# Attention output projection moved from fp32 to three-term float32r matmuls, with the rounding and remainder work spread over ScalarE, GpSimd and VectorE

A Trainium2 kernel in raw Bass, reviewed for correctness before it was run.

## The reference

~~~python
import numpy as np
import jax
import jax.numpy as jnp
def _softmax(x, axis=-1):
    return jax.nn.softmax(x, axis=axis)
def _gelu(x):
    return jax.nn.gelu(x, approximate=True)
def _silu(x):
    return jax.nn.silu(x)
def _sigmoid(x):
    return jax.nn.sigmoid(x)
def _layernorm(x, axis=-1, eps=1e-05):
    m = jnp.mean(x, axis=axis, keepdims=True)
    v = jnp.var(x, axis=axis, keepdims=True)
    return (x - m) / jnp.sqrt(v + eps)
def _scatter_add(tgt, idx, src, axis=0):
    return tgt.at[idx].add(src)
def _segment_sum(src, seg, n):
    return jax.ops.segment_sum(src, seg, n)
kernel_name = 'mk_xattn_ffn_d1_seqx_r8_60aa10'
def setup_inputs(seed: int=0):
    np.random.seed(seed)
    _w = jnp.asarray
    def _rec_inputs():
        import jax
        import jax.numpy as jnp
        _rk = jax.random.key(seed)
        x = -0.0003929 + 0.9999 * jax.random.normal(jax.random.fold_in(_rk, 1), (32, 64, 256), jnp.float32)
        _lenS = 64 - jax.random.randint(jax.random.fold_in(_rk, 7), (32,), 0, max(1, 64 // 4) + 1, jnp.int32)
        _lenS2 = 64 - jax.random.randint(jax.random.fold_in(_rk, 8), (32,), 0, max(1, 64 // 4) + 1, jnp.int32)
        _ctx_2048P = jax.random.normal(jax.random.fold_in(_rk, 11), (32, 16, 256), jnp.float32)
        _ctx_2048c = jax.random.dirichlet(jax.random.fold_in(_rk, 511), 0.3 * jnp.ones((16,), jnp.float32), (32, 64))
        _ctx_2048t = jnp.einsum('bsk,bkd->bsd', _ctx_2048c, _ctx_2048P)
        _ctx_2048t = _ctx_2048t * jax.lax.rsqrt(jnp.mean(jnp.square(_ctx_2048t)) + 1e-12) * 0.953939
        ctx_2048 = -0.000514642 + 1.00011 * (_ctx_2048t + 0.3 * jax.random.normal(jax.random.fold_in(_rk, 611), (32, 64, 256), jnp.float32))
        _validS = jnp.arange(64)[None, :] < _lenS[:, None]
        _validS2 = jnp.arange(64)[None, :] < _lenS2[:, None]
        _causal = jnp.tril(jnp.ones((64, 64), dtype=bool))
        mask_BxS2_ik0 = jnp.where(jnp.broadcast_to(_validS2[:, :], (32, 64)), 0, 1).astype(jnp.int32)
        return (x, ctx_2048, mask_BxS2_ik0)
    x, ctx_2048, mask_BxS2_ik0 = _rec_inputs()
    def _L0_xattn_setup():
        import jax, jax.numpy as jnp
        import numpy as np
        import math
        H = 256
        NH = 16
        HD = H // NH
        EPS_LN = 1e-05
        RES_SCALE_MAX = 0.3
        def _nan_clean(x, lim=10000.0):
            return jnp.nan_to_num(x, nan=0.0, posinf=lim, neginf=-lim)
        key = jax.random.key(seed)
        ks = jax.random.split(key, 12)
        B, S, T = (4, 256, 32)
        std = 1.0 / math.sqrt(H)
        return {'hidden_states': jax.random.normal(ks[0], (B, S, H), jnp.float32), 'audio_tokens': jax.random.normal(ks[1], (B, T, H), jnp.float32), 'attention_mask': jax.random.randint(ks[2], (B, T), 0, 2, jnp.int32), 'Wq': jax.random.normal(ks[3], (H, H), jnp.float32) * std, 'bq': jnp.zeros((H,), jnp.float32), 'Wk': jax.random.normal(ks[4], (H, H), jnp.float32) * std, 'bk': jnp.zeros((H,), jnp.float32), 'Wv': jax.random.normal(ks[5], (H, H), jnp.float32) * std, 'bv': jnp.zeros((H,), jnp.float32), 'Wo': jax.random.normal(ks[6], (H, H), jnp.float32) * std, 'bo': jnp.zeros((H,), jnp.float32), 'ln_gamma': jnp.ones((H,), jnp.float32), 'ln_beta': jnp.zeros((H,), jnp.float32), 'residual_scale': jnp.float32(0.05)}
    _L0_xattn_all = _L0_xattn_setup()
    _L0_xattn_in = {k: v for k, v in _L0_xattn_all.items() if k in ('Wq', 'bq', 'Wk', 'bk', 'Wv', 'bv', 'Wo', 'bo', 'ln_gamma', 'ln_beta', 'residual_scale')}
    del _L0_xattn_all
    def _L0_ffn_setup():
        import jax, jax.numpy as jnp
        import numpy as np
        NUM_EXPERTS = 8
        TOP_K = 2
        IN_DIM = 256
        BOT_DIM = 64
        BATCH, SEQ = (4, 256)
        def _gelu(x):
            return jax.nn.gelu(x, approximate=False)
        key = jax.random.key(seed)
        ks = jax.random.split(key, 8)
        scale_d = 1.0 / np.sqrt(IN_DIM)
        scale_b = 1.0 / np.sqrt(BOT_DIM)
        return {'hidden_states': jax.random.normal(ks[0], (BATCH, SEQ, IN_DIM), jnp.float32), 'gate_w': jax.random.normal(ks[1], (NUM_EXPERTS, IN_DIM), jnp.float32) * scale_d, 'wd': jax.random.normal(ks[2], (NUM_EXPERTS, BOT_DIM, IN_DIM), jnp.float32) * scale_d, 'bd': jnp.zeros((NUM_EXPERTS, BOT_DIM), jnp.float32), 'wu': jax.random.normal(ks[3], (NUM_EXPERTS, IN_DIM, BOT_DIM), jnp.float32) * scale_b * 0.02, 'bu': jnp.zeros((NUM_EXPERTS, IN_DIM), jnp.float32), 'ws_d': jax.random.normal(ks[4], (BOT_DIM, IN_DIM), jnp.float32) * scale_d, 'bs_d': jnp.zeros((BOT_DIM,), jnp.float32), 'ws_u': jax.random.normal(ks[5], (IN_DIM, BOT_DIM), jnp.float32) * scale_b * 0.02, 'bs_u': jnp.zeros((IN_DIM,), jnp.float32)}
    _L0_ffn_all = _L0_ffn_setup()
    _L0_ffn_in = {k: v for k, v in _L0_ffn_all.items() if k in ('gate_w', 'wd', 'bd', 'wu', 'bu', 'ws_d', 'bs_d', 'ws_u', 'bs_u')}
    del _L0_ffn_all
    return {'x': x, 'ctx_2048': ctx_2048, 'mask_BxS2_ik0': mask_BxS2_ik0, 'L0_xattn_Wq': _L0_xattn_in['Wq'], 'L0_xattn_bq': _L0_xattn_in['bq'], 'L0_xattn_Wk': _L0_xattn_in['Wk'], 'L0_xattn_bk': _L0_xattn_in['bk'], 'L0_xattn_Wv': _L0_xattn_in['Wv'], 'L0_xattn_bv': _L0_xattn_in['bv'], 'L0_xattn_Wo': _L0_xattn_in['Wo'], 'L0_xattn_bo': _L0_xattn_in['bo'], 'L0_xattn_ln_gamma': _L0_xattn_in['ln_gamma'], 'L0_xattn_ln_beta': _L0_xattn_in['ln_beta'], 'L0_xattn_residual_scale': _L0_xattn_in['residual_scale'], 'L0_ffn_gate_w': _L0_ffn_in['gate_w'], 'L0_ffn_wd': _L0_ffn_in['wd'], 'L0_ffn_bd': _L0_ffn_in['bd'], 'L0_ffn_wu': _L0_ffn_in['wu'], 'L0_ffn_bu': _L0_ffn_in['bu'], 'L0_ffn_ws_d': _L0_ffn_in['ws_d'], 'L0_ffn_bs_d': _L0_ffn_in['bs_d'], 'L0_ffn_ws_u': _L0_ffn_in['ws_u'], 'L0_ffn_bs_u': _L0_ffn_in['bs_u']}
def reference(x, ctx_2048, mask_BxS2_ik0, L0_xattn_Wq, L0_xattn_bq, L0_xattn_Wk, L0_xattn_bk, L0_xattn_Wv, L0_xattn_bv, L0_xattn_Wo, L0_xattn_bo, L0_xattn_ln_gamma, L0_xattn_ln_beta, L0_xattn_residual_scale, L0_ffn_gate_w, L0_ffn_wd, L0_ffn_bd, L0_ffn_wu, L0_ffn_bu, L0_ffn_ws_d, L0_ffn_bs_d, L0_ffn_ws_u, L0_ffn_bs_u):
    import jax
    import jax.numpy as jnp
    def _L0_xattn_ref(hidden_states, audio_tokens, attention_mask, Wq, bq, Wk, bk, Wv, bv, Wo, bo, ln_gamma, ln_beta, residual_scale):
        import jax, jax.numpy as jnp
        import numpy as np
        import math
        H = 256
        NH = 16
        HD = H // NH
        EPS_LN = 1e-05
        RES_SCALE_MAX = 0.3
        def _nan_clean(x, lim=10000.0):
            return jnp.nan_to_num(x, nan=0.0, posinf=lim, neginf=-lim)
        B, S, _ = hidden_states.shape
        T = audio_tokens.shape[1]
        hs = _nan_clean(hidden_states).astype(jnp.float32)
        at = _nan_clean(audio_tokens).astype(jnp.float32)
        def proj(x, W, b, L):
            y = x @ W.T + b
            return y.reshape(B, L, NH, HD).transpose(0, 2, 1, 3)
        q = _nan_clean(proj(hs, Wq, bq, S))
        k = _nan_clean(proj(at, Wk, bk, T))
        v = _nan_clean(proj(at, Wv, bv, T))
        scale = max(math.sqrt(HD), 1e-08)
        scores = jnp.einsum('bhsd,bhtd->bhst', q, k) / scale
        scores = jnp.clip(scores, -50.0, 50.0)
        scores = jnp.nan_to_num(scores, nan=0.0, posinf=50.0, neginf=-50.0)
        attend = (attention_mask.astype(jnp.float32) > 0.5)[:, None, None, :]
        scores = jnp.where(attend, scores, -10000.0)
        scores = jnp.clip(scores, -50.0, 50.0)
        probs = jax.nn.softmax(scores, axis=-1)
        probs = jnp.nan_to_num(probs, nan=0.0, posinf=1.0, neginf=0.0)
        probs = probs / (probs.sum(axis=-1, keepdims=True) + 1e-08)
        ctx = jnp.einsum('bhst,bhtd->bhsd', probs, v)
        ctx = ctx.transpose(0, 2, 1, 3).reshape(B, S, H)
        delta = _nan_clean(ctx @ Wo.T + bo)
        rs = jnp.clip(residual_scale, 0.0, RES_SCALE_MAX)
        delta = rs * delta
        mu = delta.mean(axis=-1, keepdims=True)
        var = jnp.mean((delta - mu) ** 2, axis=-1, keepdims=True)
        delta = (delta - mu) / jnp.sqrt(var + EPS_LN) * ln_gamma + ln_beta
        return delta
    def _L0_ffn_ref(hidden_states, gate_w, wd, bd, wu, bu, ws_d, bs_d, ws_u, bs_u):
        import jax, jax.numpy as jnp
        import numpy as np
        NUM_EXPERTS = 8
        TOP_K = 2
        IN_DIM = 256
        BOT_DIM = 64
        BATCH, SEQ = (4, 256)
        def _gelu(x):
            return jax.nn.gelu(x, approximate=False)
        B, S, D = hidden_states.shape
        x = hidden_states.reshape(-1, D)
        T = x.shape[0]
        logits = x @ gate_w.T
        probs = jax.nn.softmax(logits.astype(jnp.float32), axis=-1)
        rw, sel = jax.lax.top_k(probs, TOP_K)
        rw = rw / rw.sum(axis=-1, keepdims=True)
        rw = rw.astype(x.dtype)
        combine = jnp.zeros((T, NUM_EXPERTS), x.dtype).at[jnp.arange(T)[:, None], sel].add(rw)
        down = jnp.einsum('td,ebd->teb', x, wd) + bd[None]
        h = _gelu(down) * combine[:, :, None]
        expert_out = jnp.einsum('teb,edb->td', h, wu) + combine @ bu
        shared = _gelu(x @ ws_d.T + bs_d) @ ws_u.T + bs_u
        out = (expert_out + shared).reshape(B, S, D)
        return out
    x = x + _L0_xattn_ref(_layernorm(x, axis=-1), ctx_2048, mask_BxS2_ik0, L0_xattn_Wq, L0_xattn_bq, L0_xattn_Wk, L0_xattn_bk, L0_xattn_Wv, L0_xattn_bv, L0_xattn_Wo, L0_xattn_bo, L0_xattn_ln_gamma, L0_xattn_ln_beta, L0_xattn_residual_scale)
    x = x + _L0_ffn_ref(_layernorm(x, axis=-1), L0_ffn_gate_w, L0_ffn_wd, L0_ffn_bd, L0_ffn_wu, L0_ffn_bu, L0_ffn_ws_d, L0_ffn_bs_d, L0_ffn_ws_u, L0_ffn_bs_u)
    return x
_drawn_inputs = setup_inputs
def setup_inputs(seed=0):
    import zlib
    import numpy as np
    out = dict(_drawn_inputs(seed))
    spreads = {'L0_xattn_bq': (0.0, 0.1),
     'L0_xattn_bk': (0.0, 0.8),
     'L0_xattn_bv': (0.0, 0.1),
     'L0_xattn_bo': (0.0, 0.1),
     'L0_xattn_ln_gamma': (1.0, 0.2),
     'L0_xattn_ln_beta': (0.0, 0.1),
     'L0_ffn_bd': (0.0, 0.8),
     'L0_ffn_bu': (0.0, 0.1),
     'L0_ffn_bs_d': (0.0, 0.8),
     'L0_ffn_bs_u': (0.0, 0.1)}
    factors = {'L0_ffn_wd': 8.0, 'L0_ffn_wu': 8.0, 'L0_ffn_ws_d': 6.846, 'L0_ffn_ws_u': 6.072}
    for name, (base, spread) in spreads.items():
        noise = np.random.default_rng([zlib.crc32(name.encode()), seed]).standard_normal(out[name].shape)
        drawn = base * np.exp(spread * noise) if base else spread * noise
        out[name] = jnp.asarray(drawn.astype(out[name].dtype))
    for name, factor in factors.items():
        out[name] = (out[name] * factor).astype(out[name].dtype)
    return out
~~~

## The kernel before

This version passed the check below.

Parts that the change does not touch are left out, as marked.

~~~python
import numpy as np
import concourse.bass as bass
from concourse import mybir
from contextlib import ExitStack
B, S, H = 32, 64, 256
NH, HD = 16, 16
NE, BOT = 8, 64
TOK = B * S
P = 128
KT = H // P
CH = 256
NCH = TOK // CH
TPC = CH // P
BPC = CH // S
GR = 2 * CH
NG = TOK // GR
TPG = GR // P
PAIRS = NH // 2
PPH = PAIRS // KT
PM = NE * BOT // P
SG = BOT + NE
POOL_CHUNKS = (4, 6)
POOL_M = 2
NP = 3
ONES = BOT + NP * NE
LN_EPS = 1e-5
SUM_EPS = 1e-8
SCORE_SCALE = 1.0 / float(np.sqrt(HD))
E_HI = float(np.exp(50.0))
E_LO = float(np.exp(-50.0))
RES_MAX = 0.3
C_BQ, C_BK, C_BV, C_BD, C_BS, C_N = 0, KT, 2 * KT, 3 * KT, 3 * KT + PM, 3 * KT + PM + 1
def xattn_moe(nc, x, ctx_t, mask_t, wq, wk, wv, wo, bo, gamma, beta, rscale, vecs,
              wdn, wsg, wup, w5, ident_d, sel_d, out):
    f32, f32r, bf16 = mybir.dt.float32, mybir.dt.float32r, mybir.dt.bfloat16
    ALU = mybir.AluOpType
    ACT = mybir.ActivationFunctionType
    es = ExitStack()
    with es:
        def sb(name, shape, dt=f32):
            return es.enter_context(nc.sbuf_tensor(name, shape, dt))
        def sem(name):
            return es.enter_context(nc.semaphore(name))
        wq_sb, wk_sb, wo_sb = sb("wq_sb", [P, KT, H]), sb("wk_sb", [P, KT, H]), sb("wo_sb", [P, KT, H])
        wv_sb = sb("wv_sb", [P, KT, H])
        wk_hi, wk_lo = sb("wk_hi", [P, KT, H], f32r), sb("wk_lo", [P, KT, H], f32r)
        wv_hi, wv_lo = sb("wv_hi", [P, KT, H], f32r), sb("wv_lo", [P, KT, H], f32r)
        bo_sb, gamma_sb, beta_sb = sb("bo_sb", [P, H]), sb("gamma_sb", [P, H]), sb("beta_sb", [P, H])
        vec_sb = sb("vec_sb", [P, C_N])
        wdn_sb = sb("wdn_sb", [P, KT, NE * BOT])
        wsg_sb = sb("wsg_sb", [P, KT, SG])
        wdn_hi, wdn_lo = sb("wdn_hi", [P, KT, NE * BOT], f32r), sb("wdn_lo", [P, KT, NE * BOT], f32r)
        wsg_hi, wsg_lo = sb("wsg_hi", [P, KT, SG], f32r), sb("wsg_lo", [P, KT, SG], f32r)
        wup_sb = sb("wup_sb", [P, PM, H])
        wup_hi, wup_lo = sb("wup_hi", [P, PM, H], f32r), sb("wup_lo", [P, PM, H], f32r)
        w5_sb = sb("w5_sb", [ONES + 1, H])
        wobv_sb = sb("wobv_sb", [P, H])
        sel_f, sel_sb = sb("sel_f", [NP * NE, PM, P]), sb("sel_sb", [NP * NE, PM, P], bf16)
        ident_h = sb("ident_h", [P, P], bf16)
# ... lines 60 to 69 left out
        y_sb = sb("y_sb", [P, NCH * TPC * H])
        ctx_sb = sb("ctx_sb", [P, KT, CH])
        ctx_hi, ctx_lo = sb("ctx_hi", [P, KT, CH], f32r), sb("ctx_lo", [P, KT, CH], f32r)
        st1, mv1 = sb("st1", [P, TPC, 6]), sb("mv1", [P, TPC, 2])
        ve1, rstd1 = sb("ve1", [P, TPC]), sb("rstd1", [P, TPC])
        nm1, nmr1 = sb("nm1", [P, TPC]), sb("nmr1", [P, TPC])
        h_sb = sb("h_sb", [P, TPC, H])
        ht_sb = sb("ht_sb", [P, KT, CH])
        kt_sb = sb("kt_sb", [P, KT, BPC, 2, S])
        qbd = sb("qbd", [P, 2, KT, PPH, CH])
        vbd = sb("vbd", [P, BPC, PAIRS, 2, HD])
        e_sb = sb("e_sb", [P, 2, PAIRS * S])
        p_sb = sb("p_sb", [P, BPC, KT, PPH, S])
        rden = sb("rden", [P, KT * CH])
        ctxn = sb("ctxn", [P, KT, CH])
        u_sb = sb("u_sb", [P, TPC, H])
        sto, mvo = sb("sto", [P, TPC, 6]), sb("mvo", [P, TPC, 2])
        veo, pwo = sb("veo", [P, TPC]), sb("pwo", [P, TPC])
        mean_o, coef_d = sb("mean_o", [P, NCH * TPC]), sb("coef_d", [P, NCH * TPC])
        st2, mv2 = sb("st2", [P, TPC, 6]), sb("mv2", [P, TPC, 2])
        ve2, nm2 = sb("ve2", [P, TPC]), sb("nm2", [P, TPC])
        rstd2, nmr2 = sb("rstd2", [P, NCH * TPC]), sb("nmr2", [P, NCH * TPC])
        h2_sb = sb("h2_sb", [P, TPG, H])
        h2t_hi, h2t_lo = sb("h2t_hi", [P, 2, KT, GR], f32r), sb("h2t_lo", [P, 2, KT, GR], f32r)
        g_sb, gc_sb = sb("g_sb", [P, PM, GR]), sb("gc_sb", [P, PM, GR])
        gc_hi, gc_lo = sb("gc_hi", [P, PM, GR], f32r), sb("gc_lo", [P, PM, GR], f32r)
        hs_sb = sb("hs_sb", [P, 2, GR])
        lg_sb = sb("lg_sb", [SG, GR])
# ... lines 98 to 106 left out
        banks = [es.enter_context(nc.psum_tensor(f"bank{n}", [P, 512], f32)) for n in range(8)]
        b_t, b_q, b_k, b_s, b_pv, b_den, b_o = (banks[0], banks[1], banks[2], banks[3:5], banks[5],
                                                banks[6], banks[7])
        b_q0 = (banks[6], banks[5])
        b_t2, b_sg, b_gt, b_d, b_bc = banks[0], banks[1], banks[2], banks[3:5], banks[5:7]
        b_bc_of = [(*b_bc, *b_d)] * (NG - 1) + [(*b_bc, b_sg, b_bc[0])]
        b_u = (banks[7], banks[0])
        b_ct = b_gt[0:NP * NE, 0:GR // 2].bitcast(bf16)
        b_lt = b_gt[:, GR // 2:GR // 2 + TPG * NE]
        x0_in, x1_in, x23_in, xr_in = sem("x0_in"), sem("x1_in"), sem("x23_in"), sem("xr_in")
        ident_in, wq_in, wk_in, wv_in, vec_in = (sem("ident_in"), sem("wq_in"), sem("wk_in"),
                                                 sem("wv_in"), sem("vec_in"))
        mask_in, attn_w_in, ffn_w_in = sem("mask_in"), sem("attn_w_in"), sem("ffn_w_in")
        bk_par_ready, q0_ready, k0_ready = sem("bk_par_ready"), sem("q0_ready"), sem("k0_ready")
        ctx_in, stored = sem("ctx_in"), sem("stored")
        ctx_hi_ready, ctx_lo_ready, wkv_split = sem("ctx_hi_ready"), sem("ctx_lo_ready"), sem("wkv_split")
        q0_zeros = sem("q0_zeros")
        zeros_set, pool_const, ones_set, hs_ones, vbd_zeros, cap_set, rs_set = (
            sem("zeros_set"), sem("pool_const"), sem("ones_set"), sem("hs_ones"), sem("vbd_zeros"), sem("cap_set"),
            sem("rs_set"))
        stats1_raw, stats1, p_ve1, p_pw1, coef1 = (sem("stats1_raw"), sem("stats1"), sem("p_ve1"),
                                                   sem("p_pw1"), sem("coef1"))
        p_nm1, p_nm2, mvo_free = sem("p_nm1"), sem("p_nm2"), sem("mvo_free")
        bias_psum, bias_ready = sem("bias_psum"), sem("bias_ready")
        h_ready, t_psum, ht_ready = sem("h_ready"), sem("t_psum"), sem("ht_ready")
        q_psum, k_psum, v_psum = sem("q_psum"), sem("k_psum"), sem("v_psum")
        q_psum0 = (sem("q_psum0_a"), sem("q_psum0_b"))
        qt_ready, kt_ready, vbd_ready = sem("qt_ready"), sem("kt_ready"), sem("vbd_ready")
        s_psum, e_ready, p_ready = sem("s_psum"), sem("e_ready"), sem("p_ready")
        den_psum, rden_ready, ctxn_ready, o_psum = (sem("den_psum"), sem("rden_ready"),
                                                    sem("ctxn_ready"), sem("o_psum"))
        t_ready, statso_raw, statso = sem("t_ready"), sem("statso_raw"), sem("statso")
        p_veo, p_pwo, xb_ready, coef_o = sem("p_veo"), sem("p_pwo"), sem("xb_ready"), sem("coef_o")
# ... lines 140 to 207 left out
        def _(pe):
            def matmul(o, w, m, first=True, last=True):
                return nc.tensor.matmul(o, w, m, start=first, stop=last)
            def transpose_h(c):
# ... lines 212 to 218 left out
            def project(dst, w, m_sb, done_sem):
# ... lines 220 to 223 left out
                done.then_inc(done_sem, 1)
            def values(c, first=False):
                if not first:
                    pe.wait_ge(qt_ready, c)
                for g in range(BPC // 2):
                    o, keys_of = b_q[:, g * H:(g + 1) * H], slice(g * P, (g + 1) * P)
                    for k in range(KT):
                        if first:
                            done = matmul(o, ctx_sb[:, k, keys_of], wv_sb[:, k, :], k == 0, k == KT - 1)
                        else:
                            matmul(o, ctx_hi[:, k, keys_of], wv_hi[:, k, :], k == 0, False)
                            matmul(o, ctx_hi[:, k, keys_of], wv_lo[:, k, :], False, False)
                            done = matmul(o, ctx_lo[:, k, keys_of], wv_hi[:, k, :], False, k == KT - 1)
                done.then_inc(v_psum, 1)
            def scores(b, slot):
# ... lines 239 to 242 left out
                done.then_inc(s_psum, 1)
            def weigh(c, b):
                pe.wait_ge(p_ready, BPC * c + b + 1)
                for hf in range(KT):
                    for j in range(PPH):
                        matmul(b_pv[32 * j:32 * j + 32, (hf * BPC + b) * S:(hf * BPC + b + 1) * S],
                               vbd[:, b, hf * PPH + j, :, :], p_sb[:, b, hf, j, :])
            def denominators(c):
                for j in range(PPH):
                    for hf in range(KT):
                        done = matmul(b_den[32 * j:32 * j + 32, hf * CH:(hf + 1) * CH], ones_bd[:, :],
                                      p_sb[:, :, hf, j, :])
                done.then_inc(den_psum, 1)
            def project_out(c):
                pe.wait_ge(ctxn_ready, c + 1)
                for t in range(TPC):
                    for k in range(KT):
                        done = matmul(b_o[:, t * H:(t + 1) * H], ctxn[:, k, t * P:(t + 1) * P],
                                      wo_sb[:, k, :], k == 0, k == KT - 1)
                done.then_inc(o_psum, 1)
            def queries(c):
                pe.wait_ge(vbd_ready, c)
                pe.wait_ge(ht_ready, c + 1)
                project(b_q, wq_sb, ht_sb, q_psum)
            def first_queries():
                pe.wait_ge(ht_ready, 1)
                for m in range(KT):
                    for k in range(KT):
                        done = matmul(b_q0[m][:, 0:CH], wq_sb[:, k, m * P:(m + 1) * P], ht_sb[:, k, :],
                                      k == 0, k == KT - 1)
                    done.then_inc(q_psum0[m], 1)
            def keys(c):
                pe.wait_ge(ctx_lo_ready, c)
                for m in range(KT):
                    o, cols = b_k[:, m * CH:(m + 1) * CH], slice(m * P, (m + 1) * P)
                    for k in range(KT):
                        matmul(o, wk_hi[:, k, cols], ctx_hi[:, k, :], k == 0, False)
                        matmul(o, wk_hi[:, k, cols], ctx_lo[:, k, :], False, False)
                        done = matmul(o, wk_lo[:, k, cols], ctx_hi[:, k, :], False, k == KT - 1)
                done.then_inc(k_psum, 1)
            def attend(c, slot, prev, nxt):
                if prev:
                    pe.wait_ge(qt_ready, c)
                    pe.wait_ge(kt_ready, c)
                else:
                    pe.wait_ge(q0_ready, 2)
                    pe.wait_ge(k0_ready, 1)
                scores(0, slot)
                if nxt:
                    transpose_h(c + 1)
                scores(1, slot)
                if nxt:
                    queries(c + 1)
                if not nxt:
                    transpose_h2(0)
                if prev:
                    project_out(c - 1)
                pe.wait_ge(vbd_ready, c + 1)
                weigh(c, 0)
                if not nxt:
                    transpose_h2(1)
                scores(2, slot)
                weigh(c, 1)
                scores(3, slot)
                if not prev:
                    pe.wait_ge(wkv_split, 4)
                if nxt:
                    keys(c + 1)
                weigh(c, 2)
                if not nxt:
                    shared_and_gates(0)
                weigh(c, 3)
                if not nxt:
                    logits_to_tokens(0)
# ... lines 317 to 340 left out
            def shared_and_gates(g):
                pe.wait_ge(h2t_ready, 2 * g + 2)
                matmul3(b_sg[0:SG, :], wsg_hi, wsg_lo, slice(0, SG), g % 2).then_inc(sg_psum, 1)
            def logits_to_tokens(g):
                pe.wait_ge(lg_ready, g + 1)
# ... lines 346 to 361 left out
            def broadcast_combine(g, m):
# ... lines 363 to 366 left out
                matmul(b_bc_of[g][m][:, :], sel_sb[:, m, :], cr_sb[:, :]).then_inc(bc_psum, 1)
            def up(g, tiles, wait=False):
                outs = [b_u[half][:, t * H:(t + 1) * H] for half, t in tiles]
                toks = [slice(half * CH + t * P, half * CH + (t + 1) * P) for half, t in tiles]
# ... lines 371 to 378 left out
                for m in range(PM):
                    if wait and m == POOL_M:
                        pe.wait_ge(gc_lo2_ready, g + 1)
                    elif wait:
                        pe.wait_ge(gc_lo_ready, (PM - 1) * g + m + (m < POOL_M))
                    for o, tok in zip(outs, toks):
                        done = matmul(o, gc_lo[:, m, tok], wup_hi[:, m, :], False, m == PM - 1)
                return done
            def mix(g):
# ... lines 388 to 390 left out
                if g:
                    pe.wait_ge(out_ready, 2 * g)
                if nxt:
                    transpose_h2(2 * g + 2)
                if not nxt:
                    combine_to_rows(g)
                down(g, 2)
                if g and nxt:
                    combine_to_rows(g)
                if g == 0:
                    down(g, 3)
                    transpose_h2(3)
                    project_out(NCH - 1)
                    combine_to_rows(g)
                else:
                    if nxt:
                        transpose_h2(2 * g + 3)
                    pe.wait_ge(cr_ready, g + 1)
                    broadcast_combine(g, 0)
                    broadcast_combine(g, 1)
                    down(g, 3)
                    broadcast_combine(g, 2)
                if nxt:
                    pe.wait_ge(hs_ready, g + 1)
                    shared_and_gates(g + 1)
# ... lines 416 to 424 left out
                pe.wait_ge(ct_ready, g + 1)
                up(g, [(0, 0), (1, 0)], wait=True)
                if nxt:
                    logits_to_tokens(g + 1)
# ... lines 429 to 432 left out
            for m in range(KT):
                for k in range(KT):
                    done = matmul(b_k[:, m * CH:(m + 1) * CH], wk_sb[:, k, m * P:(m + 1) * P],
                                  ctx_sb[:, k, :], k == 0, k == KT - 1)
                if m == 0:
                    pe.wait_ge(ident_in, 16)
                    transpose_h(0)
            done.then_inc(k_psum, 1)
            pe.wait_ge(wq_in, 16)
            first_queries()
            pe.wait_ge(ones_set, 2)
            pe.wait_ge(vec_in, 16)
            pe.wait_ge(attn_w_in, 16 * 4)
            bias_through_wo()
            pe.wait_ge(wv_in, 16)
            values(0, True)
            attend(0, 0, False, True)
            pe.wait_ge(bias_ready, 1)
            with nc.tensor.Fori(1, NCH - 1, 2) as i:
                attend(i, 1, True, True)
                attend(i + 1, 0, True, True)
            pe.wait_ge(ffn_w_in, 16 * 5)
            pe.wait_ge(sel_ready, 1)
            pe.wait_ge(split_ready, 6)
            attend(NCH - 1, 1, True, False)
            for g in range(NG):
                mix(g)
        @block.scalar
        def _(act):
            def normalise(c):
                act.wait_ge(coef1, c + 1)
                for t in range(TPC):
                    done = nc.scalar.activation(h_sb[:, t, :], tile(x_sb, c, t), ACT.Identity,
                                                bias=nmr1[:, t:t + 1], scale=rstd1[:, t:t + 1])
                done.then_inc(h_ready, 1)
            def take_ht(c):
                act.wait_ge(t_psum, c + 1)
                nc.scalar.activation(ht_sb[:, :, :].rearrange("p k t -> p (k t)"), b_t[:, :],
                                     ACT.Copy).then_inc(ht_ready, 1)
            def place_q(c, slot, hf, src):
                for j in range(PPH):
                    r = slice(32 * j, 32 * j + 32)
                    done = nc.scalar.activation(qbd[r, slot, hf, j, :], src[r, :], ACT.Identity,
                                                bias=vec_sb[r, C_BQ + hf:C_BQ + hf + 1])
                return done
            def take_q(c, slot):
                act.wait_ge(q_psum, c)
                for hf in range(KT):
                    done = place_q(c, slot, hf, b_q[:, hf * CH:(hf + 1) * CH])
                done.then_inc(qt_ready, 1)
            def take_k(c):
                act.wait_ge(k_psum, c + 1)
                for hf in range(KT):
                    for par in range(2):
                        done = nc.scalar.activation(kt_sb[:, hf, :, par, :],
                                                    b_k[:, hf * CH:(hf + 1) * CH].rearrange("p (b s) -> p b s", s=S),
                                                    ACT.Identity, bias=bk_par[:, hf, par:par + 1],
                                                    scale=parity[:, par:par + 1])
                done.then_inc(kt_ready, 1)
            def take_v(c):
                act.wait_ge(v_psum, c + 1)
                for n in range(2):
                    for par in range(2):
                        for g in range(BPC // 2):
                            src = b_q[S * n:S * n + S, g * H + par * P:g * H + par * P + P]
                            done = nc.scalar.activation(vbd[S * par:S * par + S, 2 * g + n, :, par, :],
                                                        src.rearrange("p (q d) -> p q d", d=HD), ACT.Copy)
                done.then_inc(vbd_ready, 1)
            def exp(c, b):
                act.wait_ge(s_psum, BPC * c + b + 1)
                nc.scalar.activation(e_sb[:, b % 2, :], b_s[b % 2][:, :], ACT.Exp,
                                     scale=SCORE_SCALE).then_inc(e_ready, 1)
            def attend(c, nxt, after, next_slot=None):
                if nxt:
                    take_ht(c + 1)
                exp(c, 0)
                exp(c, 1)
                if nxt:
                    take_q(c + 1, next_slot)
                if not nxt:
                    take_h2t(0)
                    take_h2t(1)
                exp(c, 2)
                exp(c, 3)
                if after:
                    normalise(c + 2)
                elif nxt:
                    normalise2(0)
                    normalise2(1)
                if not nxt:
# ... lines 523 to 527 left out
            def normalise2(c):
                act.wait_ge(coef2, c + 1)
                for t in range(TPC):
                    n = c * TPC + t
# ... lines 532 to 534 left out
            def take_h2t(c):
                act.wait_ge(t2_psum, c + 1)
                nc.scalar.activation(h2t_hi[:, c // 2 % 2, :, c % 2 * CH:(c % 2 + 1) * CH],
                                     b_t2[:, :].rearrange("p (k t) -> p k t", k=KT),
                                     ACT.Copy).then_inc(h2t_hi_ready, 1)
            def gelu_shared(g):
                act.wait_ge(sg_psum, g + 1)
                nc.scalar.activation(hs_sb[0:BOT, g % 2, :], b_sg[0:BOT, :], ACT.Gelu,
                                     bias=vec_sb[0:BOT, C_BS:C_BS + 1]).then_inc(hs_ready, 1)
            def take_logits(g):
                act.wait_ge(sg_psum, g + 1)
                nc.scalar.activation(lg_sb[BOT:SG, :], b_sg[BOT:SG, :], ACT.Copy).then_inc(lg_ready, 1)
            def take_combine(g):
                act.wait_ge(ct_psum, g + 1)
                nc.scalar.activation(cr_sb[:, :], b_ct, ACT.Copy).then_inc(cr_ready, 1)
                nc.scalar.activation(hs_sb[BOT:ONES, g % 2, :], b_ct, ACT.Copy).then_inc(ct_ready, 1)
            def gelu(g, m):
                act.wait_ge(d_psum, PM * g + m + 1)
                nc.scalar.activation(g_sb[:, m, :], b_d[m % 2][:, :], ACT.Gelu,
                                     bias=vec_sb[:, C_BD + m:C_BD + m + 1]).then_inc(g_ready, 1)
            def round_weighed(g, m):
                act.wait_ge(gc_ready, PM * g + m + 1)
                nc.scalar.activation(gc_hi[:, m, :], gc_sb[:, m, :], ACT.Copy).then_inc(gc_hi_ready, 1)
            def mix(g):
                nxt = g < NG - 1
# ... lines 560 to 587 left out
            nc.scalar.dma_start(wv_sb[:, :, :], wv).then_inc(wv_in, 16)
            normalise(0)
            act.wait_ge(vec_in, 16)
            take_ht(0)
            normalise(1)
            act.wait_ge(q0_zeros, 1)
            act.wait_ge(q_psum0[0], 1)
            place_q(0, 0, 0, b_q0[0][:, 0:CH]).then_inc(q0_ready, 1)
            act.wait_ge(vbd_zeros, 1)
            take_v(0)
            act.wait_ge(bk_par_ready, 1)
            act.wait_ge(zeros_set, 1)
            with nc.scalar.Fori(0, NCH - 3, 2) as i:
                attend(i, True, True, 1)
                attend(i + 1, True, True, 0)
            attend(NCH - 2, True, False, 1)
            attend(NCH - 1, False, False)
            act.wait_ge(hs_ones, 1)
            gelu_shared(0)
            for g in range(NG):
                mix(g)
        @block.vector
        def _(dve):
            V = nc.vector
            def stats_x(c, n, before):
                for t in range(TPC):
                    done = V.bn_stats(st1[:, t, :], tile(x_sb, c, t))
                done.then_inc(stats1_raw, 1)
                wait_alone(dve, stats1_raw, n, stats1_raw)
                if before is not None:
                    dve.wait_ge(p_nm1, before)
                for t in range(TPC):
# ... lines 620 to 626 left out
            def divide(c):
# ... lines 628 to 630 left out
                V.tensor_tensor(ctxn[:, :, :].rearrange("p k t -> p (k t)"), b_pv[:, :], rden[:, :],
                                ALU.mult).then_inc(ctxn_ready, 1)
            def take_delta(c):
                dve.wait_ge(o_psum, c + 1)
                V.tensor_tensor(chunk(y_sb, c).rearrange("p (t d) -> p t d", d=H),
                                b_o[:, :].rearrange("p (t d) -> p t d", d=H),
# ... lines 637 to 661 left out
            def y_stats(c):
# ... lines 663 to 669 left out
                wait_alone(dve, stats2_raw, c + 1, stats1_raw)
                if not (isinstance(c, int) and c == 0):
                    dve.wait_ge(p_nm2, c)
                for t in range(TPC):
                    done = V.bn_aggr(mv2[:, t, :], st2[:, t, :])
                done.then_inc(stats2, 1)
            def round_weights():
                dve.wait_ge(ffn_w_in, 16 * 5)
                for hi, w in ((wdn_hi, wdn_sb), (wsg_hi, wsg_sb), (wup_hi, wup_sb)):
                    V.tensor_copy(hi[:, :, :], w[:, :, :]).then_inc(split_ready, 1)
                V.tensor_copy(sel_sb[:, :, :].rearrange("p m r -> p (m r)"),
                              sel_f[:, :, :].rearrange("p m r -> p (m r)"))
                V.tensor_copy(ident_h[:, :], ident).then_inc(sel_ready, 1)
            def weights_rest():
                dve.wait_ge(split_ready, 3)
                for hi, lo, w in ((wdn_hi, wdn_lo, wdn_sb), (wsg_hi, wsg_lo, wsg_sb),
                                  (wup_hi, wup_lo, wup_sb)):
                    V.tensor_tensor(lo[:, :, :], w[:, :, :], hi[:, :, :].bitcast(f32),
                                    ALU.subtract).then_inc(split_ready, 1)
            def round_ctx(c):
                dve.wait_ge(ctx_in, 16 * (c + 1))
                wait_alone(dve, v_psum, held(dve, c), stats1_raw)
                V.tensor_copy(ctx_hi[:, :, :], ctx_sb[:, :, :]).then_inc(ctx_hi_ready, 1)
            def attend(c, prev, after, last=False):
                if after:
                    n, before = held(dve, c + 3), held(dve, c + 2)
                cap(c, 0)
                cap(c, 1)
                if not last:
                    round_ctx(c + 1)
                if after:
                    stats_x(c + 2, n, before)
                if not prev:
                    round_weights()
                if last:
                    split_h2t(0)
                if isinstance(c, int) and c >= NCH - 4:
                    add_delta(c - (NCH - 4))
                    if not last:
                        y_stats(c - (NCH - 4))
                if prev:
                    take_delta(c - 1)
                if last:
                    split_h2t(1)
                cap(c, 2)
                cap(c, 3)
                if prev:
                    delta_stats(c - 1)
                if not prev:
                    weights_rest()
                if last:
                    y_stats(3)
                    choose(0)
                divide(c)
            def split_h2t(c):
                dve.wait_ge(h2t_hi_ready, c + 1)
                part = (slice(0, P), c // 2 % 2, slice(0, KT), slice(c % 2 * CH, (c % 2 + 1) * CH))
                V.tensor_tensor(h2t_lo[part], b_t2[:, :].rearrange("p (k t) -> p k t", k=KT),
                                h2t_hi[part].bitcast(f32), ALU.subtract).then_inc(h2t_ready, 1)
            def choose(g):
                dve.wait_ge(lt_psum, g + 1)
                V.tensor_copy(lt_sb[:, :, :].rearrange("p t e -> p (t e)"), b_lt).then_inc(lt_ready, 1)
# ... lines 732 to 736 left out
                V.tensor_tensor(dl[:, :].unsqueeze(2), m8[:, :, 1:2], m8[:, :, 0:1],
                                ALU.subtract).then_inc(dl_ready, 1)
                for t in range(TPG):
                    done = V.max_index(i8[:, t, :], m8[:, t, :], lt_sb[:, t, :])
# ... lines 741 to 746 left out
            def combine(c):
                dve.wait_ge(e2_ready, c + 1)
                V.tensor_scalar(s12[:, :], e2[:, :], 1.0, None, ALU.add).then_inc(s12_ready, 1)
                dve.wait_ge(s12_ready, c + 1)
                V.reciprocal(r1[:, :], s12[:, :]).then_inc(r1_ready, 1)
# ... lines 752 to 763 left out
                V.tensor_tensor(rest[:, :, :], comb[:, :, :], parts[:, :, 0, :],
                                ALU.subtract).then_inc(rest_ready, 1)
                dve.wait_ge(rest_ready, 3 * c + 2)
                V.tensor_copy(parts[:, :, 1, :], rest[:, :, :]).then_inc(rest_ready, 1)
                dve.wait_ge(rest_ready, 3 * c + 3)
                V.tensor_tensor(parts[:, :, 2, :], rest[:, :, :], parts[:, :, 1, :],
                                ALU.subtract).then_inc(comb_ready, 1)
            def write(c):
                dve.wait_ge(u_psum, c + 1)
# ... lines 773 to 779 left out
            def rest_of_weighed(g, m):
                dve.wait_ge(gc_hi_ready, PM * g + m + 1)
                V.tensor_tensor(gc_lo[:, m, :], gc_sb[:, m, :], gc_hi[:, m, :].bitcast(f32),
                                ALU.subtract).then_inc(gc_lo_ready, 1)
            def mix(g):
                nxt, after = g < NG - 1, g < NG - 2
# ... lines 786 to 861 left out
            dve.wait_ge(cap_set, 2)
            V.tensor_scalar(e_cap[:, :], mask_f[:, :], E_LO, None, ALU.max).then_inc(cap_set, 1)
            dve.wait_ge(cap_set, 3)
            dve.wait_ge(attn_w_in, 16 * 4)
            dve.wait_ge(bias_psum, 1)
            V.tensor_tensor(wobv_sb[:, :], b_o[:, 0:H], bo_sb[:, :], ALU.add).then_inc(bias_ready, 1)
            dve.wait_ge(wk_in, 16)
            V.tensor_copy(wk_hi[:, :, :], wk_sb[:, :, :]).then_inc(wkv_split, 1)
# ... lines 870 to 872 left out
            for hi, lo, w in ((wk_hi, wk_lo, wk_sb), (wv_hi, wv_lo, wv_sb)):
                V.tensor_tensor(lo[:, :, :], w[:, :, :], hi[:, :, :].bitcast(f32),
                                ALU.subtract).then_inc(wkv_split, 1)
            dve.wait_ge(x23_in, 16)
            attend(0, False, True)
# ... lines 878 to 888 left out
        def _(pool):
            G = nc.gpsimd
            def coef_x(c, n, first=False):
                wait_alone(pool, stats1, n, pool_const)
                G.tensor_scalar(ve1[:, :].unsqueeze(2), mv1[:, :, 1:2], LN_EPS, 1.0, ALU.add,
# ... lines 894 to 921 left out
            def add_delta(c):
                n = by_pool(c) + 1
                for t in range(TPC):
                    i = c * TPC + t
                    G.tensor_scalar(tile(y_sb, c, t), tile(y_sb, c, t), mean_o[:, i:i + 1], coef_d[:, i:i + 1],
                                    ALU.subtract, ALU.mult).then_inc(yp_norm, 1)
                    pool.wait_ge(yp_norm, TPC * (n - 1) + t + 1)
                y_tiles = chunk(y_sb, c).rearrange("p (t d) -> p t d", d=H)
# ... lines 930 to 940 left out
                pool.wait_ge(p_nm2, c + 1)
                G.tensor_tensor(rstd2[:, bass.ds(c * TPC, TPC)], ve2[:, :], neg_half[:, :],
                                ALU.pow).then_inc(p_pw2, 1)
                pool.wait_ge(p_pw2, c + 1)
                G.tensor_tensor(nmr2[:, bass.ds(c * TPC, TPC)], nm2[:, :], rstd2[:, bass.ds(c * TPC, TPC)],
                                ALU.mult).then_inc(coef2, 1)
                pool.wait_ge(coef2, c + 1)
            def rest_of_ctx(c):
                pool.wait_ge(ctx_hi_ready, c)
                G.tensor_tensor(ctx_lo[:, :, :], ctx_sb[:, :, :], ctx_hi[:, :, :].bitcast(f32),
                                ALU.subtract).then_inc(ctx_lo_ready, 1)
                pool.wait_ge(ctx_lo_ready, c)
            def attend(c, prev, after, nxt=True):
                if nxt:
                    rest_of_ctx(c + 1)
                if after:
                    coef_x(c + 2, held(pool, c + 3))
                    pool.wait_ge(coef1, c + 3)
                if prev:
                    coef_delta(c - 1)
            def exp_difference(c):
                pool.wait_ge(dl_ready, c + 1)
                G.tensor_tensor(e2[:, :], base_e[:, :], dl[:, :], ALU.pow).then_inc(e2_ready, 1)
            def rest_of_weighed(g):
                pool.wait_ge(gc_hi_ready, PM * g + POOL_M + 1)
                G.tensor_tensor(gc_lo[:, POOL_M, :], gc_sb[:, POOL_M, :], gc_hi[:, POOL_M, :].bitcast(f32),
                                ALU.subtract).then_inc(gc_lo2_ready, 1)
                pool.wait_ge(gc_lo2_ready, g + 1)
            for n, (dst, value) in enumerate(((neg_half, -0.5), (base_e, float(np.e)))):
                G.memset(dst[:, :], value).then_inc(pool_const, 1)
                pool.wait_ge(pool_const, n + 1)
            G.memset(mean_o[:, :], 0.0).then_inc(mvo_free, 1)
            pool.wait_ge(mvo_free, 1)
            G.memset(vbd[:, :, :, :, :], 0.0).then_inc(vbd_zeros, 1)
            pool.wait_ge(vbd_zeros, 1)
            coef_x(0, 1, True)
            pool.wait_ge(coef1, 1)
            coef_x(1, 2)
            pool.wait_ge(coef1, 2)
            G.memset(qbd[:, 1, :, :, :], 0.0).then_inc(zeros_set, 1)
            pool.wait_ge(zeros_set, 1)
            attend(0, False, True)
            pool.wait_ge(xr_in, 16)
            pool.wait_ge(attn_w_in, 16 * 4)
            pool.wait_ge(rs_set, 2)
            with nc.gpsimd.Fori(1, NCH - 4) as i:
                attend(i, True, True)
            for c in range(4):
                if c < 3:
                    rest_of_ctx(NCH - 3 + c)
                if c < 2:
                    coef_x(NCH - 2 + c, NCH - 1 + c)
                    pool.wait_ge(coef1, NCH - 1 + c)
                if c < 3:
                    pool.wait_ge(stats2, c + 1)
                    coef_y(c, c + 1)
                attend(NCH - 4 + c, True, False, False)
            pool.wait_ge(stats2, 4)
            coef_y(3, 4)
            exp_difference(0)
            pool.wait_ge(e2_ready, 1)
# ... lines 1002 to 1021 left out
_ORDER = ["x", "ctx_t", "mask_t", "wq", "wk", "wv", "wo", "bo", "gamma", "beta", "rscale", "vecs",
          "wdn", "wsg", "wup", "w5", "ident_d", "sel_d"]
def _layout(i):
# ... lines 1025 to 1045 left out
    d["ident_d"] = np.concatenate([np.eye(P, dtype=np.float32),
                                   np.tile(np.arange(NE, dtype=np.float32), (P, 1)),
                                   np.tile(np.repeat(np.eye(2, dtype=np.float32), HD, axis=0), (P // HD // 2, 1))],
# ... lines 1049 to 1054 left out
def kernel(**inputs):
# ... lines 1056 to 1060 left out
    for name in _ORDER:
        arrays[f"in_{name}"] = data[name]
        args.append(nc.dram_tensor(f"in_{name}", data[name].shape, mybir.dt.from_np(data[name].dtype),
                                   kind="ExternalInput").ap())
    args.append(nc.dram_tensor("out_y", (TOK, H), mybir.dt.float32, kind="ExternalOutput").ap())
# ... lines 1066 to 1069 left out
~~~

## The change

The output projection of chunks 0 to 6 becomes a hi/lo split product, `ctxn_hi*wo_hi + ctxn_hi*wo_lo + ctxn_lo*wo_hi`, in float32r instead of an fp32 matmul. ScalarE rounds `ctxn`, GpSimd forms the remainder, and VectorE splits `wo_sb` once during chunk 0, while the FFN weight remainders move from VectorE to GpSimd. TensorE issues `weigh(c, 0)` ahead of `project_out(c - 1)` so that the extra hops are hidden. The last chunk keeps the fp32 projection as `project_last_out`.

~~~diff
--- before.py
+++ after.py
@@ -43,8 +43,9 @@
             return es.enter_context(nc.semaphore(name))
         wq_sb, wk_sb, wo_sb = sb("wq_sb", [P, KT, H]), sb("wk_sb", [P, KT, H]), sb("wo_sb", [P, KT, H])
         wv_sb = sb("wv_sb", [P, KT, H])
         wk_hi, wk_lo = sb("wk_hi", [P, KT, H], f32r), sb("wk_lo", [P, KT, H], f32r)
+        wo_hi, wo_lo = sb("wo_hi", [P, KT, H], f32r), sb("wo_lo", [P, KT, H], f32r)
         wv_hi, wv_lo = sb("wv_hi", [P, KT, H], f32r), sb("wv_lo", [P, KT, H], f32r)
         bo_sb, gamma_sb, beta_sb = sb("bo_sb", [P, H]), sb("gamma_sb", [P, H]), sb("beta_sb", [P, H])
         vec_sb = sb("vec_sb", [P, C_N])
         wdn_sb = sb("wdn_sb", [P, KT, NE * BOT])
@@ -81,8 +82,9 @@
         e_sb = sb("e_sb", [P, 2, PAIRS * S])
         p_sb = sb("p_sb", [P, BPC, KT, PPH, S])
         rden = sb("rden", [P, KT * CH])
         ctxn = sb("ctxn", [P, KT, CH])
+        ctxn_hi, ctxn_lo = sb("ctxn_hi", [P, KT, CH], f32r), sb("ctxn_lo", [P, KT, CH], f32r)
         u_sb = sb("u_sb", [P, TPC, H])
         sto, mvo = sb("sto", [P, TPC, 6]), sb("mvo", [P, TPC, 2])
         veo, pwo = sb("veo", [P, TPC]), sb("pwo", [P, TPC])
         mean_o, coef_d = sb("mean_o", [P, NCH * TPC]), sb("coef_d", [P, NCH * TPC])
@@ -118,8 +120,10 @@
                                                  sem("wv_in"), sem("vec_in"))
         mask_in, attn_w_in, ffn_w_in = sem("mask_in"), sem("attn_w_in"), sem("ffn_w_in")
         bk_par_ready, q0_ready, k0_ready = sem("bk_par_ready"), sem("q0_ready"), sem("k0_ready")
         ctx_in, stored = sem("ctx_in"), sem("stored")
+        ctxn_hi_ready, ctxn_lo_ready, wo_split = sem("ctxn_hi_ready"), sem("ctxn_lo_ready"), sem("wo_split")
+        ffn_rest = sem("ffn_rest")
         ctx_hi_ready, ctx_lo_ready, wkv_split = sem("ctx_hi_ready"), sem("ctx_lo_ready"), sem("wkv_split")
         q0_zeros = sem("q0_zeros")
         zeros_set, pool_const, ones_set, hs_ones, vbd_zeros, cap_set, rs_set = (
             sem("zeros_set"), sem("pool_const"), sem("ones_set"), sem("hs_ones"), sem("vbd_zeros"), sem("cap_set"),
@@ -253,9 +257,21 @@
                         done = matmul(b_den[32 * j:32 * j + 32, hf * CH:(hf + 1) * CH], ones_bd[:, :],
                                       p_sb[:, :, hf, j, :])
                 done.then_inc(den_psum, 1)
             def project_out(c):
-                pe.wait_ge(ctxn_ready, c + 1)
+                pe.wait_ge(ctxn_hi_ready, c + 1)
+                for t in range(TPC):
+                    o, tok = b_o[:, t * H:(t + 1) * H], slice(t * P, (t + 1) * P)
+                    for k in range(KT):
+                        matmul(o, ctxn_hi[:, k, tok], wo_hi[:, k, :], k == 0, False)
+                        matmul(o, ctxn_hi[:, k, tok], wo_lo[:, k, :], False, False)
+                    if t == 0:
+                        pe.wait_ge(ctxn_lo_ready, c + 1)
+                    for k in range(KT):
+                        done = matmul(o, ctxn_lo[:, k, tok], wo_hi[:, k, :], False, k == KT - 1)
+                done.then_inc(o_psum, 1)
+            def project_last_out():
+                pe.wait_ge(ctxn_ready, NCH)
                 for t in range(TPC):
                     for k in range(KT):
                         done = matmul(b_o[:, t * H:(t + 1) * H], ctxn[:, k, t * P:(t + 1) * P],
                                       wo_sb[:, k, :], k == 0, k == KT - 1)
@@ -294,12 +310,12 @@
                 if nxt:
                     queries(c + 1)
                 if not nxt:
                     transpose_h2(0)
+                pe.wait_ge(vbd_ready, c + 1)
+                weigh(c, 0)
                 if prev:
                     project_out(c - 1)
-                pe.wait_ge(vbd_ready, c + 1)
-                weigh(c, 0)
                 if not nxt:
                     transpose_h2(1)
                 scores(2, slot)
                 weigh(c, 1)
@@ -399,9 +415,9 @@
                     combine_to_rows(g)
                 if g == 0:
                     down(g, 3)
                     transpose_h2(3)
-                    project_out(NCH - 1)
+                    project_last_out()
                     combine_to_rows(g)
                 else:
                     if nxt:
                         transpose_h2(2 * g + 3)
@@ -447,14 +463,16 @@
             pe.wait_ge(wv_in, 16)
             values(0, True)
             attend(0, 0, False, True)
             pe.wait_ge(bias_ready, 1)
+            pe.wait_ge(wo_split, 2)
             with nc.tensor.Fori(1, NCH - 1, 2) as i:
                 attend(i, 1, True, True)
                 attend(i + 1, 0, True, True)
             pe.wait_ge(ffn_w_in, 16 * 5)
             pe.wait_ge(sel_ready, 1)
-            pe.wait_ge(split_ready, 6)
+            pe.wait_ge(split_ready, 3)
+            pe.wait_ge(ffn_rest, 3)
             attend(NCH - 1, 1, True, False)
             for g in range(NG):
                 mix(g)
         @block.scalar
@@ -501,13 +519,18 @@
             def exp(c, b):
                 act.wait_ge(s_psum, BPC * c + b + 1)
                 nc.scalar.activation(e_sb[:, b % 2, :], b_s[b % 2][:, :], ACT.Exp,
                                      scale=SCORE_SCALE).then_inc(e_ready, 1)
-            def attend(c, nxt, after, next_slot=None):
+            def round_attention(c):
+                act.wait_ge(ctxn_ready, c + 1)
+                nc.scalar.activation(ctxn_hi[:, :, :], ctxn[:, :, :], ACT.Copy).then_inc(ctxn_hi_ready, 1)
+            def attend(c, nxt, after, next_slot=None, prev=True):
                 if nxt:
                     take_ht(c + 1)
                 exp(c, 0)
                 exp(c, 1)
+                if prev:
+                    round_attention(c - 1)
                 if nxt:
                     take_q(c + 1, next_slot)
                 if not nxt:
                     take_h2t(0)
@@ -596,11 +619,13 @@
             act.wait_ge(vbd_zeros, 1)
             take_v(0)
             act.wait_ge(bk_par_ready, 1)
             act.wait_ge(zeros_set, 1)
-            with nc.scalar.Fori(0, NCH - 3, 2) as i:
-                attend(i, True, True, 1)
-                attend(i + 1, True, True, 0)
+            attend(0, True, True, 1, prev=False)
+            with nc.scalar.Fori(1, NCH - 3, 2) as i:
+                attend(i, True, True, 0)
+                attend(i + 1, True, True, 1)
+            attend(NCH - 3, True, True, 0)
             attend(NCH - 2, True, False, 1)
             attend(NCH - 1, False, False)
             act.wait_ge(hs_ones, 1)
             gelu_shared(0)
@@ -679,14 +704,13 @@
                     V.tensor_copy(hi[:, :, :], w[:, :, :]).then_inc(split_ready, 1)
                 V.tensor_copy(sel_sb[:, :, :].rearrange("p m r -> p (m r)"),
                               sel_f[:, :, :].rearrange("p m r -> p (m r)"))
                 V.tensor_copy(ident_h[:, :], ident).then_inc(sel_ready, 1)
-            def weights_rest():
-                dve.wait_ge(split_ready, 3)
-                for hi, lo, w in ((wdn_hi, wdn_lo, wdn_sb), (wsg_hi, wsg_lo, wsg_sb),
-                                  (wup_hi, wup_lo, wup_sb)):
-                    V.tensor_tensor(lo[:, :, :], w[:, :, :], hi[:, :, :].bitcast(f32),
-                                    ALU.subtract).then_inc(split_ready, 1)
+            def split_wo():
+                V.tensor_copy(wo_hi[:, :, :], wo_sb[:, :, :]).then_inc(wo_split, 1)
+                dve.wait_ge(wo_split, 1)
+                V.tensor_tensor(wo_lo[:, :, :], wo_sb[:, :, :], wo_hi[:, :, :].bitcast(f32),
+                                ALU.subtract).then_inc(wo_split, 1)
             def round_ctx(c):
                 dve.wait_ge(ctx_in, 16 * (c + 1))
                 wait_alone(dve, v_psum, held(dve, c), stats1_raw)
                 V.tensor_copy(ctx_hi[:, :, :], ctx_sb[:, :, :]).then_inc(ctx_hi_ready, 1)
@@ -715,9 +739,9 @@
                 cap(c, 3)
                 if prev:
                     delta_stats(c - 1)
                 if not prev:
-                    weights_rest()
+                    split_wo()
                 if last:
                     y_stats(3)
                     choose(0)
                 divide(c)
@@ -949,9 +973,23 @@
                 pool.wait_ge(ctx_hi_ready, c)
                 G.tensor_tensor(ctx_lo[:, :, :], ctx_sb[:, :, :], ctx_hi[:, :, :].bitcast(f32),
                                 ALU.subtract).then_inc(ctx_lo_ready, 1)
                 pool.wait_ge(ctx_lo_ready, c)
+            def rest_of_attention(c):
+                pool.wait_ge(ctxn_hi_ready, c + 1)
+                G.tensor_tensor(ctxn_lo[:, :, :], ctxn[:, :, :], ctxn_hi[:, :, :].bitcast(f32),
+                                ALU.subtract).then_inc(ctxn_lo_ready, 1)
+                pool.wait_ge(ctxn_lo_ready, c + 1)
+            def weights_rest():
+                pool.wait_ge(split_ready, 3)
+                for n, (hi, lo, w) in enumerate(((wdn_hi, wdn_lo, wdn_sb), (wsg_hi, wsg_lo, wsg_sb),
+                                                 (wup_hi, wup_lo, wup_sb))):
+                    G.tensor_tensor(lo[:, :, :], w[:, :, :], hi[:, :, :].bitcast(f32),
+                                    ALU.subtract).then_inc(ffn_rest, 1)
+                    pool.wait_ge(ffn_rest, n + 1)
             def attend(c, prev, after, nxt=True):
+                if prev and nxt:
+                    rest_of_attention(c - 1)
                 if nxt:
                     rest_of_ctx(c + 1)
                 if after:
                     coef_x(c + 2, held(pool, c + 3))
@@ -979,14 +1017,16 @@
             pool.wait_ge(coef1, 2)
             G.memset(qbd[:, 1, :, :, :], 0.0).then_inc(zeros_set, 1)
             pool.wait_ge(zeros_set, 1)
             attend(0, False, True)
+            weights_rest()
             pool.wait_ge(xr_in, 16)
             pool.wait_ge(attn_w_in, 16 * 4)
             pool.wait_ge(rs_set, 2)
             with nc.gpsimd.Fori(1, NCH - 4) as i:
                 attend(i, True, True)
             for c in range(4):
+                rest_of_attention(NCH - 5 + c)
                 if c < 3:
                     rest_of_ctx(NCH - 3 + c)
                 if c < 2:
                     coef_x(NCH - 2 + c, NCH - 1 + c)
~~~

## The check

The check is the build for the chip, then a run in the instruction-level simulator with its race detector on. The run must end, and the outputs must be finite and agree with the reference within bounds. The ways it can end:

A. it passes
B. a data race: two accesses to the same memory (SBUF, PSUM or DRAM) that nothing orders, a PSUM bank conflict among them
C. a semaphore race: a wait that different increments can meet, or an increment or clear that is not ordered with a wait and can change what the wait sees
D. deadlock or hang: instructions wait on each other for ever, whether the build finds the cycle, the simulator stops, or the run times out
E. NaN or inf turns up in an output or on the way
F. wrong values: finite, but they differ from the reference by more than the check allows
G. a read of memory that was never written or still holds another tile's data, or an access out of bounds
H. the build refuses the kernel: no space, an operand or instruction that the hardware rules do not allow, or a check of the builder such as low-precision accumulation
I. the chip stops the program with an error

## The review, before the run

**Moved `weigh(c, 0)`, bank 5.** `weigh` overwrites `b_pv`, which `divide(c-1)` reads. Previously `project_out(c-1)` waited on `ctxn_ready` first, and that guard no longer precedes the write. What remains is `pe.wait_ge(p_ready, BPC * c + b + 1)`. That increment belongs to `cap(c, 0)`, which VectorE runs after `divide(c-1)`. The passing version already relies on a later VectorE increment covering earlier work: `sel_sb` is covered by the `sel_ready` increment on `ident_h`. The body of `cap` is not shown, so this is the ordering that deserves the least trust.

**`ctxn`.** It is written by `divide(c)` and read by `round_attention(c)` and `rest_of_attention(c)`. The next write is `divide(c+1)`, after `take_delta(c)` has waited `o_psum >= c+1`. TensorE gives that increment only after waiting on both `ctxn_hi_ready` and `ctxn_lo_ready`. Safe.

**`ctxn_hi`, `ctxn_lo`, `b_o`.** Rewriting any of them for c+1 traces back to `ctxn_ready >= c+2`, hence to `o_psum >= c+1` and the end of `project_out(c)`. For `b_o`, `take_delta(c)` also precedes `divide(c+1)`. Safe.

**Counts, NCH = 8.**
- ScalarE: `attend(0, prev=False)`, then `Fori(1, 5, 2)` covers 1 to 4, then 5, 6, 7. That gives 7 increments of `ctxn_hi_ready`.
- The `next_slot` sequence stays 1,0,1,0,1,0,1, and `normalise` still reaches chunk 7.
- GpSimd: `Fori(1, 4)` handles remainders 0 to 2. The tail's `rest_of_attention(NCH - 5 + c)` handles 3 to 6, and `attend(..., False)` skips it. That gives 7.
- TensorE: `project_out(0..6)`, then `project_last_out` on `ctxn_ready >= 8`. `o_psum` reaches 8.
- `split_ready` now stops at 3, `ffn_rest` at 3 and `wo_split` at 2. The visible waits match.

**Deadlock.** `round_attention(c-1)` follows `exp(c,0)` and `exp(c,1)`. Both need only scores that TensorE issues before `project_out`. `weigh(c,0)` needs `cap(c,0)`, which precedes VectorE's wait in `take_delta(c-1)`.

In the GpSimd tail, `rest_of_attention(3)` precedes `coef_x(6)`. ScalarE rounds chunk 3 before `normalise(6)`, so there is no cycle. In chunk 7, `transpose_h2(1)` comes after `project_out(6)` and `take_h2t(1)` after `round_attention(6)`; that is also acyclic. `weights_rest` needs only VectorE's chunk-0 work.

**Weights.** VectorE waited `attn_w_in` for all four loads in its prologue, before `split_wo`. It waits on its own `wo_split` between hi and lo. TensorE waits `wo_split >= 2` before its loop, and `ffn_rest` before `attend(7)` first uses the FFN remainders. GpSimd waits for its own completion after each new subtract.

**PSUM accumulation.** The t=0 group finishes before the t=1 group's start flag. The Trainium skill's PSUM page says a start clears status bits of the bank, not its data, so the finished t=0 half survives. Each group starts once at k=0 and then adds five products.

**Build and types.** Float32r writes by ScalarE copy, VectorE copy and GpSimd subtract all have precedents (`h2t_hi`, `wk_hi`, `ctx_lo`). The matmul shapes match those in `values`.

**Space.** Four new tensors add 8 KiB per partition. The visible allocations sum to about 181 KB before the change. `x_sb` (about 16 KB) and small hidden tensors bring it to about 201 KB, and the change makes it about 210 KB. The Trainium skill's SBUF page gives roughly 208 KiB usable, or 212,992 bytes. It appears to fit, with only a few KB to spare.

**Numerics.** Only lo*lo is dropped, as in the existing key and value projections. That error should be far below typical gaps in the top-2 gate.

Chances: A 83%, B 4%, C 1%, D 3%, E 1%, F 2%, G 1%, H 5%, I 0%.

Forecast: A

## The result

The version passed the check.

## Which parts matter

Each of these was run through the same check:

- the change without its part at lines 600 to 719 (from `with nc.scalar.Fori(0, NCH - 3, 2) as i:`) of the kernel before: read memory that it had not written, or went out of bounds ("RuntimeError: Attempt to read data for sbuf tensor ctxn (id: 64) accessed memory that's uninitialized")
- the change without its part at lines 953 to 989 (from `def attend(c, prev, after, nxt=True):`) of the kernel before: deadlocked ("DeadlockException: Deadlock detected! / simulate(): machine quiescent with 31 timeline(s) still parked — deadlock: /   core 0 I-1166: parked on SemWait { wait: SyncWait { sync_type: semaphore, id: 153, ant_name: Some("s_psum"), wait_mode: sem_ge_reg, wait_value: None, wait_reg: Some("Activation_tmp_1163") }, receive_overhead_ns: 8 }")

## Why

The check passed. Two runs with part of the change left out show that the ScalarE/VectorE part and the GpSimd part are each needed.

**First trip of ScalarE.** `round_attention(c - 1)` has nothing to round in chunk 0. The new code peels that chunk with `attend(0, True, True, 1, prev=False)`. The run without the part at lines 600 to 719 kept `with nc.scalar.Fori(0, NCH - 3, 2) as i:` and the default `prev=True`. ScalarE then calls `round_attention(-1)`, whose wait is `ctxn_ready >= 0`. That is met at once, and the simulator reported an uninitialised read of `ctxn`. The same part holds `split_wo`, so that run alone does not show that `split_wo` is needed. By the code, TensorE's `pe.wait_ge(wo_split, 2)` could not be met without it.

**Counts.** With NCH = 8, ScalarE's loop takes i = 1 and 3, covering chunks 1 to 4, and chunks 5, 6 and 7 follow. That makes seven roundings, of attention chunks 0 to 6. GpSimd gives remainders 0 to 2 in its loop and 3 to 6 through `rest_of_attention(NCH - 5 + c)`. TensorE consumes seven in `project_out` and takes chunk 7 through `project_last_out` on `ctxn_ready`.

**The GpSimd link.** The run without lines 953 to 989 removed every increment of `ctxn_lo_ready`, and it deadlocked. In chunk 1, TensorE issues `scores(0)`, `scores(1)` and `weigh(1, 0)`, then enters `project_out(0)` and stops at `pe.wait_ge(ctxn_lo_ready, c + 1)`. `scores(2)` comes later in its code. ScalarE has passed `exp(1, 0)`, `exp(1, 1)` and `round_attention(0)`. `exp(1, 2)` needs `s_psum >= 7`, while four scores of chunk 0 and two of chunk 1 make six. The printed line, ScalarE parked on `s_psum`, fits this; it does not print the count.

**Position of the rounding.** `round_attention(c - 1)` stands after `exp(c, 1)` and before `exp(c, 2)`. Below `exp(c, 2)` it would close a cycle: TensorE in `project_out(c - 1)` would wait for the rounding, and ScalarE would wait for `scores(2)`, which TensorE issues afterwards. Not run.

**Reuse of buffers.** `divide(c)` writes `ctxn` again only after `take_delta(c - 1)` has waited `o_psum >= c`. TensorE raises `o_psum` after waiting for both halves, so ScalarE and GpSimd have finished reading `ctxn`. The rewrites of `ctxn_hi` and `ctxn_lo` come after that `ctxn` write, so the previous projection has finished with them too. Dropping TensorE's wait on `ctxn_lo_ready` would open a stale read of `ctxn_lo` and take this ordering away from GpSimd's read of `ctxn`. Not run.

**The moved `weigh(c, 0)`.** It writes `b_pv` before `project_out(c - 1)` has shown that `divide(c - 1)` read it. What is left is `pe.wait_ge(p_ready, BPC * c + b + 1)`, with VectorE running `divide(c - 1)` before `cap(c, 0)`. The race detector accepted this. The body of `cap` is left out, so the exact increment that orders it is not shown.

**Weight splits.** `split_ready` now ends at 3 and `ffn_rest` at 3, and TensorE waits for exactly these. Keeping the old wait for 6 could never have been met. Not run.

**What is not settled.** Neither the margin in value nor the SBUF space left is printed. Each omitted part holds several edits, so the runs prove the parts needed, not each line.

## On a chip

By the Trainium skill's PSUM page, a TensorE write that meets a VectorE read in one bank and quadrant raises an error on hardware and can spoil the data, so the earlier rewrite of `b_pv` depends on `divide(c - 1)` having truly finished when `p_ready` is raised. Whether float32r products round on the chip as in the simulator rests on nothing shown.

## The review in hindsight

The forecast was right. The deciding steps were the counts and the deadlock paragraph: seven increments against seven waits, and "Both need only scores that TensorE issues before `project_out`". The deadlocked run fits that same chain once its GpSimd link is removed.

One real gap is that the review used `attend(0, prev=False)` only as a line in a count. It did not say that the default would call `round_attention(-1)`, whose wait for zero is met at once and whose read of `ctxn` comes before any write. The code showed this, and the first run with a part left out failed with an uninitialised read of `ctxn`.

The place named as least trusted, the `b_pv` rewrite, held. The space estimate was an inference that the build confirmed only as far as that the kernel fits.

## What to carry to other kernels

When a stage working on the previous item is added to a pipelined loop, check the first trip: a wait computed from the index can come to zero, which passes at once and guards nothing, so that trip must leave the stage out, as the peeled chunk does here. Then place the new stage on each in-order engine and ask what it needs from work that stands behind its consumer elsewhere. When one product is split over several engines, count the increments of each link over loop, peeled trips and tail, since one missing link can stop engines that never name its semaphore.
